# A change to a kernel

A Trainium2 kernel in raw Bass. Each change is traced through the code before it is run; then its result is given, and at the end why.

## The inputs

From the reference program:

~~~python
kernel_name = 'mk_gnn_preln_d1_gnn_r8_87a6ae'
_drawn_inputs = setup_inputs
def setup_inputs(seed: int=0):
    np.random.seed(seed)
    _w = jnp.asarray
    def _rec_inputs():
        import jax
        import jax.numpy as jnp
        _gk = jax.random.key(seed)
        x = -0.0005121 + 1.001 * jax.random.normal(jax.random.fold_in(_gk, 1), (6250, 64), jnp.float32)
        src = jax.random.randint(jax.random.fold_in(_gk, 2), (200000,), 0, 6250, jnp.int32)
        dst = jax.random.randint(jax.random.fold_in(_gk, 3), (200000,), 0, 6250, jnp.int32)
        _o = jnp.argsort(dst, stable=True)
        src = src[_o]
        dst = dst[_o]
        edge_attr_64 = -7.08334e-05 + 0.999895 * jax.random.normal(jax.random.fold_in(_gk, 11), (200000, 64), jnp.float32)
        return (x, src, dst, edge_attr_64)
    x, src, dst, edge_attr_64 = _rec_inputs()
    def _L0_gnn_setup():
        import jax, jax.numpy as jnp
        import numpy as np
        N_BONDS = 6250
        N_EDGES = 75000
        BOND_DIM = 64
        SPH_DIM = 64
        UNITS = 64
        key = jax.random.key(seed)
        k1, k2, k3, k4, k5 = jax.random.split(key, 5)
        bond_features = jax.random.normal(k1, (N_BONDS, BOND_DIM), dtype=jnp.float32)
        edges_sph_features = jax.random.normal(k2, (N_EDGES, SPH_DIM), dtype=jnp.float32)
        seg = jnp.sort(jax.random.randint(k3, (N_EDGES,), 0, N_BONDS, dtype=jnp.int32))
        nbr = jax.random.randint(k4, (N_EDGES,), 0, N_BONDS, dtype=jnp.int32)
        edges_neighbor = jnp.stack([seg, nbr], axis=1)
        kernel = jax.random.normal(k5, (BOND_DIM + SPH_DIM, UNITS), dtype=jnp.float32) * 0.05
        bias = jnp.zeros((UNITS,), dtype=jnp.float32)
        return {'bond_features': bond_features, 'edges_sph_features': edges_sph_features, 'edges_neighbor': edges_neighbor, 'kernel': kernel, 'bias': bias}
    _L0_gnn_all = _L0_gnn_setup()
    _L0_gnn_in = {k: v for k, v in _L0_gnn_all.items() if k in ('kernel', 'bias')}
    del _L0_gnn_all
    return {'x': x, 'src': src, 'dst': dst, 'edge_attr_64': edge_attr_64, 'L0_gnn_kernel': _L0_gnn_in['kernel'], 'L0_gnn_bias': _L0_gnn_in['bias']}
def setup_inputs(seed=0):
    import zlib
    import numpy as np
    out = dict(_drawn_inputs(seed))
    spreads = {'L0_gnn_bias': (0.0, 0.426)}
    factors = {}
    for name, (base, spread) in spreads.items():
        noise = np.random.default_rng([zlib.crc32(name.encode()), seed]).standard_normal(out[name].shape)
        drawn = base * np.exp(spread * noise) if base else spread * noise
        out[name] = jnp.asarray(drawn.astype(out[name].dtype))
    for name, factor in factors.items():
        out[name] = (out[name] * factor).astype(out[name].dtype)
    return out
~~~

## The kernel

This version passes the check below. Lines that stand in the diff are not repeated here, as marked.

~~~python
import concourse.bass as bass
# ... lines 2 to 21 stand in the diff
    assert CHUNKS % 2 == 1 and REST_P * CHUNK_J == N_EDGES - CHUNKS * CHUNK
    ctx = ExitStack()
    with ctx:
        def sb(name, shape, dt):
            return ctx.enter_context(nc.sbuf_tensor(name, shape, dt))
        def pb(name, shape, dt):
# ... lines 28 to 34 stand in the diff
        before = sb("before", [P, P], fp32)
        iota_span = sb("iota_span", [P, SPAN], fp32)
        spare_row = sb("spare_row", [P, 1], fp32)
        ones = sb("ones", [P, 1], fp32)
# ... lines 39 to 44 stand in the diff
        cur = [sb(f"cur{b}", [P, 4, CHUNK_J], fp32) for b in range(2)]
        same = sb("same", [P, CHUNK_J, P], fp32)
        earlier = sb("earlier", [P, CHUNK_J, P], fp32)
        dup = sb("dup", [P, CHUNK_J], fp32)
# ... lines 49 to 97 stand in the diff
        ln_std = sem("ln_std")
        h_ready = sem("h_ready")
# ... lines 100 to 105 stand in the diff
        turned_kept = sem("turned_kept")
        covered = sem("covered")
        total = sem("total")
        bad_ready = sem("bad_ready")
        z_landed = [sem(f"z_landed{b}") for b in range(2)]
        w_landed = [sem(f"w_landed{b}") for b in range(2)]
        cur_ready = sem("cur_ready")
        span_ready = sem("span_ready")
        t_ready = sem("t_ready")
        m_ready = sem("m_ready")
        z_ready = sem("z_ready")
        z_kept = sem("z_kept")
# ... lines 118 to 125 stand in the diff
        f_clamped = sem("f_clamped")
        f_inside = sem("f_inside")
        f_outside = sem("f_outside")
        f_rows = sem("f_rows")
        f_masked = sem("f_masked")
        f_t = sem("f_t")
        f_m = sem("f_m")
        f_earlier = sem("f_earlier")
        f_dup = sem("f_dup")
        f_move = sem("f_move")
        f_to = sem("f_to")
        f_y = sem("f_y")
        f_kept = sem("f_kept")
        f_added = sem("f_added")
        F_ALL = 16 * CHUNK_J
        stored = sem("stored")
        full = CHUNKS * CHUNK
        dst_c = dst[0:full].rearrange("(c e) -> c e", e=CHUNK)
# ... lines 144 to 163 stand in the diff
                with eng.Fori(1, CHUNKS) as c:
                    body(c, P)
                body(CHUNKS, REST_P)
        groups = ((0, P), (1, CHUNKS + 1 - P))
# ... lines 168 to 183 stand in the diff
                c = turn * 2 + b
                until(sp, z_ready, 2 * (c - 1))
                piece = attr_rest if n == REST_P else attr_c[c, :, :, :]
                sp.dma_start(z[b][0:n, :, 0:F], piece).then_inc(z_landed[b], 16)
            def load_run(turn, b, n):
                c = turn * 2 + b
                base = sp.value_load(base_row[0:1, bass.ds(c, 1)], min_val=0, max_val=N_NODES - SPAN)
                until(sp, y_ready, c - 1)
                sp.dma_start(w_rows[b][F:Z_COLS, :], hw_dram[bass.ds(base, SPAN), :]).then_inc(w_landed[b], 16)
# ... lines 193 to 233 stand in the diff
            nc.gpsimd.memset(src_chunk[:, 1, :], -1).then_inc(rest_clear, 1)
            nc.gpsimd.memset(dst_chunk[:, 1, :], -1).then_inc(rest_clear, 1)
            nc.gpsimd.memset(zeros, 0.0).then_inc(zero_ready, 1)
            nc.gpsimd.memset(ones[:, :], 1.0)
            nc.gpsimd.memset(before[:, :], 1.0)
            nc.gpsimd.memset(ident[:, :], 0.0).then_inc(consts, 1)
            pool.wait_ge(consts, 1)
            nc.gpsimd.affine_select(out=ident[:, :], in_=ident[:, :], pattern=[[-1, P]], base=0,
                                    channel_multiplier=1, compare_op=ALU.not_equal, fill=1.0)
            nc.gpsimd.affine_select(out=before[:, :], in_=before[:, :], pattern=[[-1, P]], base=0,
                                    channel_multiplier=1, compare_op=ALU.is_gt, fill=0.0)
            nc.gpsimd.iota(iota_span[:, :], pattern=[[1, SPAN]], base=0, channel_multiplier=0, **pos)
            nc.gpsimd.iota(spare_row[:, :], pattern=[[1, 1]], base=N_NODES, channel_multiplier=1,
                           **pos).then_inc(consts, 1)
            def add(turn, b, n):
# ... lines 249 to 262 stand in the diff
                pool.wait_ge(f_idx, c + 1)
                pool.nop(nofuse=True)
                for j in range(CHUNK_J):
                    nc.gpsimd.indirect_dma_start(
                        out=z[0][0:n, j, 0:F], out_offset=None, in_=hw_dram,
                        in_offset=bass.IndirectOffsetOnAxis(ap=to_row[1][0:n, j:j + 1], axis=0)).then_inc(f_rows, 16)
                pool.wait_ge(f_to, c + 1)
# ... lines 270 to 300 stand in the diff
                    act.wait_ge(z_ready, 2 * c + h + 1)
                    if h == 0:
                        until(act, y_ready, c)
                    nc.scalar.copy(zt[:, h * HALF_J:(h + 1) * HALF_J, 0:n],
# ... lines 305 to 317 stand in the diff
            def link(ins):
# ... lines 319 to 369 stand in the diff
                                      ).then_inc(cur_ready, 1)
            def compare(turn, b, n):
                c = turn * 2 + b
                until(vec, y_ready, c - 1)
                fetch(c, b)
                vec.wait_ge(cur_ready, c + 1)
                until(vec, z_ready, 2 * (c - 1))
                nc.vector.tensor_tensor(
                    z[b][:, :, F:Z_COLS],
                    iota_span[:, :].unsqueeze(1).broadcast_to([P, CHUNK_J, SPAN]),
                    cur[b][:, REL, :].unsqueeze(2).broadcast_to([P, CHUNK_J, SPAN]),
                    ALU.is_equal).then_inc(span_ready, 1)
                until(vec, z_ready, 2 * c)
                for h in range(2):
                    js = slice(h * HALF_J, (h + 1) * HALF_J)
                    vec.wait_ge(t_ready, 2 * c + h + 1)
                    nc.vector.tensor_tensor(same[0:n, js, 0:n], ps_t[0:n, h, :, 0:n],
                                            cur[b][0:n, SRC, js].unsqueeze(2).broadcast_to([n, HALF_J, n]),
                                            ALU.is_equal).then_inc(m_ready, 1)
                vec.wait_ge(m_ready, 2 * c + 2)
                nc.vector.tensor_tensor(earlier[0:n, :, 0:n], same[0:n, :, 0:n],
                                        before[0:n, 0:n].unsqueeze(1).broadcast_to([n, CHUNK_J, n]),
                                        ALU.mult).then_inc(step1, 1)
                vec.wait_ge(step1, c + 1)
                nc.vector.tensor_reduce(dup[0:n, :], earlier[0:n, :, 0:n], AX.X, ALU.add).then_inc(step2, 1)
                vec.wait_ge(step2, c + 1)
# ... lines 396 to 408 stand in the diff
                                      tab[:, bass.ds(c, 1), :, :].rearrange("p c s j -> p (c s j)")
                                      ).then_inc(f_cur, 1)
                vec.wait_ge(f_cur, c + 1)
                nc.vector.tensor_copy(to_row[1][:, :], cur[0][:, DST, :]).then_inc(f_idx, 1)
                rel, outside = cur[0][:, REL, :], cur[1][:, REL, :]
                nc.vector.tensor_scalar(outside, rel, 0.0, SPAN - 1.0, ALU.max, ALU.min).then_inc(f_clamped, 1)
                vec.wait_ge(f_clamped, c + 1)
                nc.vector.tensor_tensor(outside, outside, rel, ALU.is_equal).then_inc(f_inside, 1)
                vec.wait_ge(f_inside, c + 1)
                nc.vector.tensor_scalar(outside, outside, -1.0, 1.0, ALU.mult, ALU.add).then_inc(f_outside, 1)
                vec.wait_ge(f_outside, c + 1)
                vec.wait_ge(f_rows, F_ALL * (c + 1))
                rows = z[0][0:n, :, 0:F]
                nc.vector.tensor_tensor(rows, rows, outside[0:n, :].unsqueeze(2).broadcast_to([n, CHUNK_J, F]),
                                        ALU.mult).then_inc(f_masked, 1)
                vec.wait_ge(f_t, c + 1)
                nc.vector.tensor_tensor(
                    same[0:n, :, 0:n], ps_t[0:n, :, :, 0:n].rearrange("p h k e -> p (h k) e"),
                    cur[0][0:n, SRC, :].unsqueeze(2).broadcast_to([n, CHUNK_J, n]), ALU.is_equal).then_inc(f_m, 1)
                vec.wait_ge(f_m, c + 1)
                nc.vector.tensor_tensor(earlier[0:n, :, 0:n], same[0:n, :, 0:n],
                                        before[0:n, 0:n].unsqueeze(1).broadcast_to([n, CHUNK_J, n]),
                                        ALU.mult).then_inc(f_earlier, 1)
                vec.wait_ge(f_earlier, c + 1)
                nc.vector.tensor_reduce(dup[0:n, :], earlier[0:n, :, 0:n], AX.X, ALU.add).then_inc(f_dup, 1)
                vec.wait_ge(f_dup, c + 1)
                nc.vector.scalar_tensor_tensor(dup[0:n, :], dup[0:n, :], 1.0, cur[0][0:n, AWAY, :], ALU.min,
                                               ALU.mult).then_inc(f_move, 1)
                vec.wait_ge(f_move, c + 1)
# ... lines 438 to 491 stand in the diff
                for h in range(2):
                    until(pe, m_ready, 2 * c + h - 1)
                    pe.nop(nofuse=True)
                    for k in range(HALF_J):
                        j = h * HALF_J + k
                        last = nc.tensor.matmul(ps_t[0:n, h, k, 0:n], cur[b][0:n, SRC, j:j + 1].broadcast_to([n, n]),
                                                ident[0:n, 0:n], start=True, stop=True)
                    last.then_inc(t_ready, 1)
                pe.wait_ge(z_landed[b], 16 * (turn + 1))
                pe.wait_ge(span_ready, c + 1)
                for h in range(2):
                    pe.wait_ge(m_ready, 2 * c + h + 1)
                    until(pe, z_kept, 2 * c + h - 1)
                    pe.nop(nofuse=True)
                    for k in range(HALF_J):
                        j = h * HALF_J + k
                        last = nc.tensor.matmul(ps_z[0:Z_COLS, h, k, 0:n], z[b][0:n, j, :], same[0:n, j, 0:n],
                                                start=True, stop=True)
                    last.then_inc(z_ready, 1)
                pe.wait_ge(w_landed[b], 16 * (turn + 1))
                pe.wait_ge(z_kept, 2 * c + 2)
                until(pe, y_kept, c - 1)
                pe.nop(nofuse=True)
# ... lines 515 to 521 stand in the diff
                for j in range(CHUNK_J):
                    last = nc.tensor.matmul(ps_t[0:n, j // HALF_J, j % HALF_J, 0:n],
                                            cur[0][0:n, SRC, j:j + 1].broadcast_to([n, n]),
                                            ident[0:n, 0:n], start=True, stop=True)
                last.then_inc(f_t, 1)
                pe.wait_ge(f_m, c + 1)
                pe.wait_ge(f_masked, c + 1)
                pe.nop(nofuse=True)
                for j in range(CHUNK_J):
                    last = nc.tensor.matmul(ps_y[0:n, 0, j, :], same[0:n, j, 0:n], z[0][0:n, j, 0:F],
                                            start=True, stop=True)
                last.then_inc(f_y, 1)
            further(pe, multiply_further)
def kernel(**inputs):
    import numpy as _np
    import concourse.bacc as _bacc
    from concourse import mybir as _mybir
    from concourse.bass_utils import run_bass_kernel_spmd as _run
    names = ["x", "src", "dst", "edge_attr_64", "L0_gnn_kernel", "L0_gnn_bias"]
    nc = _bacc.Bacc("TRN2", target_bir_lowering=False, num_devices=1)
    arrays, args = {}, []
    for name in names:
        a = _np.ascontiguousarray(inputs[name])
        arrays[f"in_{name}_dram"] = a
        args.append(nc.dram_tensor(f"in_{name}_dram", a.shape, _mybir.dt.from_np(a.dtype), kind="ExternalInput").ap())
    out = nc.dram_tensor("out_dram", (N_NODES, F), _mybir.dt.float32, kind="ExternalOutput").ap()
    gnn_kernel(nc, *args, out)
    r = _run(nc, [arrays], core_ids=[0])
    return r.results[0]["out_dram"]
~~~

## The check

Each version is built for the chip and then run in the instruction-level simulator with its race detector on. The run must end, and the outputs must be finite and agree with the reference within bounds. A version can fail by a data race, a semaphore race, a deadlock, NaN or inf, wrong values, a read of memory that it has not written, or a refusal by the build. The simulator fills memory that was never written with NaN and refuses most reads of bytes that still belong to an earlier tile.

## Change 1, to the kernel above

~~~diff
--- before.py
+++ after.py
@@ -2,20 +2,25 @@
 from concourse import mybir
 from contextlib import ExitStack
 N_NODES, N_EDGES, F, P = 6250, 200000, 64, 128
-HI = -(-N_NODES // P)
-LAST = N_NODES - (HI - 1) * P
+BLOCKS = -(-N_NODES // P)
+LAST = N_NODES - (P - 1) * BLOCKS
+PARTS = ((0, LAST), (LAST, BLOCKS))
 CHUNK_J = 8
 CHUNK = CHUNK_J * P
 CHUNKS = N_EDGES // CHUNK
 REST_P = (N_EDGES - CHUNKS * CHUNK) // CHUNK_J
 SPAN = 40
 Z_COLS = F + SPAN
-ACCS = 4
-ROUNDS = CHUNK_J // ACCS
 HALF_J = CHUNK_J // 2
 TURNS = (CHUNKS + 1) // 2
 SRC, REL, AWAY, DST = range(4)
-ACC_ROWS = N_NODES + P
+ACCS = CHUNK_J
+FEW = ACCS // 2
+FEW_FROM = 2 * (TURNS - 2)
+HW_ROWS = P * BLOCKS
+ACC_BLOCKS = -(-(N_NODES + P) // P)
+ACC_ROWS = P * ACC_BLOCKS
+GROUPS = -(-BLOCKS // CHUNK_J)
 def gnn_kernel(nc, x, src, dst, attr, kern, bias, out):
     fp32, i32 = mybir.dt.float32, mybir.dt.int32
     ALU, ACT, AX = mybir.AluOpType, mybir.ActivationFunctionType, mybir.AxisListType
@@ -28,7 +33,7 @@
             return ctx.enter_context(nc.psum_tensor(name, shape, dt))
         def sem(name):
             return ctx.enter_context(nc.semaphore(name))
-        xres = sb("xres", [P, HI, F], fp32)
+        xres = sb("xres", [P, BLOCKS, F], fp32)
         tab = sb("tab", [P, CHUNKS + 1, 4, CHUNK_J], fp32)
         base_row = sb("base_row", [1, CHUNKS + 1], i32)
         ident = sb("ident", [P, P], fp32)
@@ -39,6 +44,7 @@
         w_h = sb("w_h", [F, F], fp32)
         bias_b = sb("bias_b", [P, F], fp32)
         cover = sb("cover", [P, 3], fp32)
+        base_b = sb("base_b", [P, CHUNKS + 1], fp32)
         bad = sb("bad", [1, 1], i32)
         z = [sb(f"z{b}", [P, CHUNK_J, Z_COLS], fp32) for b in range(2)]
         w_rows = [sb(f"w_rows{b}", [Z_COLS, F], fp32) for b in range(2)]
@@ -49,49 +55,46 @@
         zt = sb("zt", [Z_COLS, CHUNK_J, P], fp32)
         y = [sb(f"y{b}", [P, CHUNK_J, F], fp32) for b in range(2)]
         to_row = [sb(f"to_row{b}", [P, CHUNK_J], i32) for b in range(2)]
-        acc_in = sb("acc_in", [P, 8, HI, F], fp32)
-        zeros = acc_in[:, 0, :, :]
-        ln = acc_in[:, 1, :, :]
-        ln_sq = acc_in[:, 2, :, :]
+        acc_in = sb("acc_in", [P, ACCS, BLOCKS, F], fp32)
+        slot_pairs = acc_in[:, :, :, :].rearrange("p (s a) b f -> p s (a b f)", a=2)
+        zeros = slot_pairs[:, 0, 0:ACC_BLOCKS * F].rearrange("p (b f) -> p b f", f=F)
+        ln = acc_in[:, 2, :, :]
+        ln_sq = acc_in[:, 3, :, :]
         hw = acc_in[:, 3, :, :]
-        ht = acc_in[0:F, 4:6, :, :].rearrange("p a b c -> p (a b c)")[:, 0:HI * P]
-        chunk_rows = acc_in[:, 6:8, :, :].rearrange("p a b c -> p (a b c)")
-        dst_chunk = chunk_rows[:, 0:2 * CHUNK].bitcast(i32).rearrange("p (g e) -> p g e", e=CHUNK)
-        src_chunk = chunk_rows[:, 2 * CHUNK:4 * CHUNK].bitcast(i32).rearrange("p (g e) -> p g e", e=CHUNK)
+        ht = slot_pairs[0:F, 2, 0:BLOCKS * P]
+        dst_chunk = slot_pairs[:, 3, 0:2 * CHUNK].bitcast(i32).rearrange("p (g e) -> p g e", e=CHUNK)
+        src_chunk = slot_pairs[:, 3, 2 * CHUNK:4 * CHUNK].bitcast(i32).rearrange("p (g e) -> p g e", e=CHUNK)
         chunk_f = sb("chunk_f", [P, 2, 2, CHUNK], fp32)
         base_f = sb("base_f", [P, 2], fp32)
-        ln_m = sb("ln_m", [P, HI], fp32)
-        ln_var = sb("ln_var", [P, HI], fp32)
-        ln_rstd = sb("ln_rstd", [P, HI], fp32)
+        ln_m = sb("ln_m", [P, BLOCKS], fp32)
+        ln_var = sb("ln_var", [P, BLOCKS], fp32)
+        ln_rstd = sb("ln_rstd", [P, BLOCKS], fp32)
         ps_t = pb("ps_t", [P, 2, HALF_J, P], fp32)
         ps_z = pb("ps_z", [P, 2, HALF_J, P], fp32)
         ps_y = pb("ps_y", [P, 2, CHUNK_J, F], fp32)
         ps_p = pb("ps_p", [P, 2, 512], fp32)
         acc = [nc.dram_tensor(f"acc{j}", [ACC_ROWS, F], fp32, kind="Internal").ap() for j in range(ACCS)]
-        hw_dram = nc.dram_tensor("hw_dram", [N_NODES, F], fp32, kind="Internal").ap()
-        base_b = sb("base_b", [P, CHUNKS + 1], fp32)
+        hw_dram = nc.dram_tensor("hw_dram", [HW_ROWS, F], fp32, kind="Internal").ap()
         in_run = chunk_f[:, :, :, :].rearrange("p a b c -> p (a b c)")[:, 0:(CHUNKS + 1) * CHUNK_J].rearrange(
             "p (c j) -> p c j", j=CHUNK_J)
-        def turned_bank(i):
-            t = (ps_t, ps_z)[i % 2]
-            return t[:, :, :, :].rearrange("p a b c -> p (a b) c")
+        in_ps_t, in_ps_z = (t[:, :, :, :].rearrange("p a b c -> p (a b) c") for t in (ps_t, ps_z))
+        in_ps_p = ps_p[:, :, :].rearrange("p a (b c) -> p (a b) c", c=P)
         def ps_y_bank(i):
             return ps_y[:, i, :, :].rearrange("p j f -> p (j f)")
-        chunk_in = sem("chunk_in")
-        hw_part = sem("hw_part")
+        chunk_in = [sem(f"chunk_in{g}") for g in range(2)]
+        rest_clear = sem("rest_clear")
         base_turned = sem("base_turned")
-        step1, step2, step3 = sem("earlier_ready"), sem("dup_ready"), sem("move_ready")
-        rest_clear = sem("rest_clear")
-        base_in = sem("base_in")
+        base_kept = sem("base_kept")
         base_ready = sem("base_ready")
         x_clear = sem("x_clear")
-        x_in = sem("x_in")
+        x_in = [sem(f"x_in{i}") for i in range(2)]
         w_in = sem("w_in")
         bias_in = sem("bias_in")
         zero_ready = sem("zero_ready")
-        zeroed = [sem(f"zeroed{j}") for j in range(ACCS)]
+        zeroed = [sem(f"zeroed{a}") for a in range(ACCS)]
         consts = sem("consts")
         dve = sem("dve")
+        step1, step2, step3 = sem("earlier_ready"), sem("dup_ready"), sem("move_ready")
         ln_centred = sem("ln_centred")
         ln_squared = sem("ln_squared")
         ln_var_ready = sem("ln_var_ready")
@@ -100,6 +103,7 @@
         ht_ready = sem("ht_ready")
         ht_kept = sem("ht_kept")
         hw_ready = sem("hw_ready")
+        hw_kept = sem("hw_kept")
         hw_stored = sem("hw_stored")
         rows_ready = sem("rows_ready")
         turned = sem("turned")
@@ -118,8 +122,8 @@
         y_ready = sem("y_ready")
         y_kept = sem("y_kept")
         row_ready = sem("row_ready")
-        added = [sem(f"added{j}") for j in range(ACCS)]
-        acc_landed = [sem(f"acc_landed{j}") for j in range(ACCS)]
+        added = [sem(f"added{a}") for a in range(ACCS)]
+        acc_landed = [[sem(f"acc_landed{a}_{i}") for i in range(2)] for a in range(ACCS)]
         out_ready = sem("out_ready")
         f_cur = sem("f_cur")
         f_idx = sem("f_idx")
@@ -144,20 +148,33 @@
         src_c = src[0:full].rearrange("(c e) -> c e", e=CHUNK)
         attr_c = attr[0:full, :].rearrange("(c p j) f -> c p j f", p=P, j=CHUNK_J)
         attr_rest = attr[full:N_EDGES, :].rearrange("(p j) f -> p j f", j=CHUNK_J)
-        def blocks_of(t):
-            return t[0:(HI - 1) * P, :].rearrange("(b p) f -> p b f", p=P), t[(HI - 1) * P:N_NODES, :]
+        def rows_of(t, part):
+            b0, b1 = part
+            most = t[0:(P - 1) * BLOCKS, :].rearrange("(p b) f -> p b f", b=BLOCKS)[:, b0:b1, :]
+            if b0 >= LAST:
+                return most, None
+            return most, t[(P - 1) * BLOCKS + b0:N_NODES, :].rearrange("(p b) f -> p b f", p=1)
+        def adds_before(a, c):
+            if not isinstance(c, int) or c <= FEW_FROM:
+                return c
+            return FEW_FROM + (c - FEW_FROM) * (ACCS // FEW if a < FEW else 0)
         def until(eng, semaphore, value):
             if not isinstance(value, int) or value > 0:
                 eng.wait_ge(semaphore, value)
-        def chunks(eng, body):
+        def chunks(eng, body, between_turns=None):
             body(0, 0, P)
             body(0, 1, P)
-            with eng.Fori(1, TURNS - 1) as turn:
+            if between_turns:
+                between_turns()
+            with eng.Fori(1, TURNS - 2) as turn:
                 body(turn, 0, P)
                 body(turn, 1, P)
+            body(TURNS - 2, 0, P)
+            body(TURNS - 2, 1, P)
             body(TURNS - 1, 0, P)
             body(TURNS - 1, 1, REST_P)
         def further(eng, body):
+            eng.wait_ge(bad_ready, 1)
             unfit = eng.value_load(bad[0:1, 0:1], min_val=0, max_val=1)
             with eng.If(unfit > 0):
                 body(0, P)
@@ -168,16 +185,14 @@
         block = ctx.enter_context(nc.Block())
         @block.sync
         def _(sp):
+            pairs = ((src_chunk, src, src_c), (dst_chunk, dst, dst_c))
+            for rows, arr, arr_c in pairs:
+                sp.dma_start(rows[:, 0, :], arr_c[0:P, :]).then_inc(chunk_in[0], 16)
             sp.wait_ge(rest_clear, 2)
-            for rows, arr, arr_c in ((src_chunk, src, src_c), (dst_chunk, dst, dst_c)):
-                sp.dma_start(rows[:, 0, :], arr_c[0:P, :]).then_inc(chunk_in, 16)
-                sp.dma_start(rows[0:CHUNKS - P, 1, :], arr_c[P:CHUNKS, :]).then_inc(chunk_in, 16)
+            for rows, arr, arr_c in pairs:
+                sp.dma_start(rows[0:CHUNKS - P, 1, :], arr_c[P:CHUNKS, :]).then_inc(chunk_in[1], 16)
                 sp.dma_start(rows[CHUNKS - P:CHUNKS - P + 1, 1, 0:N_EDGES - full],
-                             arr[full:N_EDGES].rearrange("(a e) -> a e", a=1)).then_inc(chunk_in, 16)
-            with nc.allow_non_contiguous_dma(reason="one word per chunk"):
-                sp.dma_start(base_row[0:1, 0:CHUNKS], dst_c[:, 0:1].rearrange("c a -> a c")).then_inc(base_in, 16)
-            sp.dma_start(base_row[0:1, CHUNKS:CHUNKS + 1],
-                         dst[full:full + 1].rearrange("(a e) -> a e", a=1)).then_inc(base_in, 16)
+                             arr[full:N_EDGES].rearrange("(a e) -> a e", a=1)).then_inc(chunk_in[1], 16)
             for b in range(2):
                 sp.dma_start(w_rows[b][0:F, :], kern[F:2 * F, :]).then_inc(w_in, 16)
             def load_attr(turn, b, n):
@@ -193,41 +208,46 @@
             def load(turn, b, n):
                 load_attr(turn, b, n)
                 load_run(turn, b, n)
+            def zero(a):
+                sp.dma_start(acc[a].rearrange("(p b) f -> p b f", p=P), zeros).then_inc(zeroed[a], 16)
             load_attr(0, 0, P)
             load_attr(0, 1, P)
-            for j in range(ACCS):
-                if j == 0:
-                    sp.wait_ge(zero_ready, 1)
-                most = acc[j][0:HI * P, :].rearrange("(p b) f -> p b f", p=P)
-                sp.dma_start(most, zeros).then_inc(zeroed[j], 16)
-                sp.dma_start(acc[j][HI * P:ACC_ROWS, :], zeros[0:ACC_ROWS - HI * P, 0, :]).then_inc(zeroed[j], 16)
-                if j == 0:
-                    sp.wait_ge(hw_part, -(-HI // CHUNK_J))
-                    most, last = blocks_of(hw_dram)
-                    sp.dma_start(most, hw[:, 0:HI - 1, :]).then_inc(hw_stored, 16)
-                    sp.dma_start(last, hw[0:LAST, HI - 1, :]).then_inc(hw_stored, 16)
+            sp.wait_ge(zero_ready, 1)
+            for a in range(FEW):
+                zero(a)
+            sp.wait_ge(hw_kept, GROUPS)
+            sp.dma_start(hw_dram.rearrange("(p b) f -> p b f", p=P), hw).then_inc(hw_stored, 16)
             sp.wait_ge(base_ready, 1)
-            sp.wait_ge(hw_stored, 32)
+            sp.wait_ge(hw_stored, 16)
             load_run(0, 0, P)
             load_run(0, 1, P)
-            with sp.Fori(1, TURNS - 1) as turn:
+            for a in range(FEW, ACCS):
+                zero(a)
+            sp.wait_ge(base_ready, 2)
+            with sp.Fori(1, TURNS - 2) as turn:
                 load(turn, 0, P)
                 load(turn, 1, P)
+            for b in range(2):
+                load(TURNS - 2, b, P)
             load(TURNS - 1, 0, P)
             load(TURNS - 1, 1, REST_P)
+            def read_back(a, part, i=0):
+                b0, b1 = part
+                rows = acc[a][0:HW_ROWS, :].rearrange("(p b) f -> p b f", p=P)
+                sp.dma_start(acc_in[:, a, b0:b1, :], rows[:, b0:b1, :]).then_inc(acc_landed[a][i], 16)
+            for a in range(FEW, ACCS):
+                sp.wait_ge(added[a], 16 * adds_before(a, CHUNKS + 1))
+                read_back(a, (0, BLOCKS))
+            sp.wait_ge(bad_ready, 1)
             unfit = sp.value_load(bad[0:1, 0:1], min_val=0, max_val=1)
             with sp.If(unfit > 0):
                 sp.wait_ge(f_added, F_ALL * (CHUNKS + 1))
-            for j in range(ACCS):
-                sp.wait_ge(added[j], 16 * ROUNDS * (CHUNKS + 1))
-                most, last = blocks_of(acc[j])
-                sp.dma_start(acc_in[:, j, 0:HI - 1, :], most).then_inc(acc_landed[j], 16)
-                sp.dma_start(acc_in[0:LAST, j, HI - 1, :], last).then_inc(acc_landed[j], 16)
-            most, last = blocks_of(out)
-            sp.wait_ge(out_ready, 1)
-            sp.dma_start(most, xres[:, 0:HI - 1, :]).then_inc(stored, 16)
-            sp.dma_start(last, xres[0:LAST, HI - 1, :]).then_inc(stored, 16)
-            sp.wait_ge(stored, 32)
+            for i, part in enumerate(PARTS):
+                for a in range(FEW):
+                    if i == 0:
+                        sp.wait_ge(added[a], 16 * adds_before(a, CHUNKS + 1))
+                    read_back(a, part, i)
+            sp.wait_ge(stored, 16 * 3)
         @block.gpsimd
         def _(pool):
             pos = dict(allow_small_or_imprecise_dtypes=True)
@@ -249,14 +269,15 @@
                 c = turn * 2 + b
                 pool.wait_ge(row_ready, c + 1)
                 pool.wait_ge(y_kept, c + 1)
+                few = isinstance(c, int) and c >= FEW_FROM
                 for j in range(CHUNK_J):
-                    a = j % ACCS
-                    if isinstance(c, int) and c == 0 and j < ACCS:
-                        pool.wait_ge(zeroed[a], 32)
-                    until(pool, added[a], 16 * (ROUNDS * c + j // ACCS))
+                    a = j % FEW if few else j
+                    if isinstance(c, int) and c == 0:
+                        pool.wait_ge(zeroed[a], 16)
+                    until(pool, added[a], 16 * (adds_before(a, c) + (j // FEW if few else 0)))
                     pool.nop(nofuse=True)
                     nc.gpsimd.indirect_dma_start(
-                        out=acc[j % ACCS][:, :], out_offset=bass.IndirectOffsetOnAxis(ap=to_row[b][0:n, j:j + 1], axis=0),
+                        out=acc[a][:, :], out_offset=bass.IndirectOffsetOnAxis(ap=to_row[b][0:n, j:j + 1], axis=0),
                         in_=y[b][0:n, j, :], in_offset=None, compute_op=ALU.add).then_inc(added[a], 16)
             chunks(pool, add)
             def add_further(c, n):
@@ -270,31 +291,35 @@
                 pool.wait_ge(f_kept, c + 1)
                 pool.nop(nofuse=True)
                 for j in range(CHUNK_J):
+                    if j == FEW:
+                        pool.wait_ge(f_added, 16 * FEW + F_ALL * c)
+                        pool.nop(nofuse=True)
                     nc.gpsimd.indirect_dma_start(
-                        out=acc[j % ACCS][:, :], out_offset=bass.IndirectOffsetOnAxis(ap=to_row[0][0:n, j:j + 1], axis=0),
+                        out=acc[j % FEW][:, :], out_offset=bass.IndirectOffsetOnAxis(ap=to_row[0][0:n, j:j + 1], axis=0),
                         in_=y[0][0:n, j, :], in_offset=None, compute_op=ALU.add).then_inc(f_added, 16)
             further(pool, add_further)
         @block.scalar
         def _(act):
-            act.wait_ge(x_clear, 1)
-            most, last = blocks_of(x)
-            act.dma_start(xres[:, 0:HI - 1, :], most).then_inc(x_in, 16)
-            act.dma_start(xres[0:LAST, HI - 1, :], last).then_inc(x_in, 16)
+            for i, (b0, b1) in enumerate(PARTS):
+                most, last = rows_of(x, PARTS[i])
+                if last is None:
+                    act.wait_ge(x_clear, 1)
+                act.dma_start(xres[0:P - 1, b0:b1, :], most).then_inc(x_in[i], 16)
+                if last is not None:
+                    act.dma_start(xres[P - 1:P, b0:b1, :], last).then_inc(x_in[i], 16)
             act.dma_start(w_h[:, :], kern[0:F, :]).then_inc(w_in, 16)
             act.dma_start(bias_b[:, :], bias.rearrange("(a f) -> a f", a=1).broadcast_to([P, F])).then_inc(bias_in, 16)
-            act.wait_ge(ln_centred, 1)
-            nc.scalar.square(ln_sq, ln).then_inc(ln_squared, 1)
-            act.wait_ge(ln_var_ready, 1)
-            nc.scalar.sqrt(ln_rstd[:, :], ln_var[:, :]).then_inc(ln_std, 1)
-            for i, b in enumerate(range(0, HI, HALF_J)):
-                n = min(HALF_J, HI - b)
-                act.wait_ge(ht_ready, i + 1)
-                nc.scalar.copy(ht[:, b * P:(b + n) * P], ps_p[0:F, i % 2, 0:n * P]).then_inc(ht_kept, 1)
-            for i, b in enumerate(range(0, HI, CHUNK_J)):
-                n = min(CHUNK_J, HI - b)
-                act.wait_ge(hw_ready, i + 1)
-                last = nc.scalar.copy(hw[:, b:b + n, :].rearrange("p b f -> p (b f)"), ps_y_bank(i % 2)[:, 0:n * F])
-                last.then_inc(hw_part, 1)
+            for i, (b0, b1) in enumerate(PARTS):
+                act.wait_ge(ln_centred, i + 1)
+                nc.scalar.square(ln_sq[:, b0:b1, :], ln[:, b0:b1, :]).then_inc(ln_squared, 1)
+            for i, (b0, b1) in enumerate(PARTS):
+                act.wait_ge(ln_var_ready, i + 1)
+                nc.scalar.sqrt(ln_rstd[:, b0:b1], ln_var[:, b0:b1]).then_inc(ln_std, 1)
+            for g in range(GROUPS):
+                n = min(CHUNK_J, BLOCKS - g * CHUNK_J)
+                act.wait_ge(ht_ready, g + 1)
+                nc.scalar.copy(ht[:, g * CHUNK_J * P:(g * CHUNK_J + n) * P].rearrange("p (b c) -> p b c", c=P),
+                               (in_ps_p, in_ps_z)[g % 2][0:F, 0:n, :]).then_inc(ht_kept, 1)
             def keep(turn, b, n):
                 c = turn * 2 + b
                 for h in range(2):
@@ -305,13 +330,19 @@
                                    ps_z[0:Z_COLS, h, :, 0:n]).then_inc(z_kept, 1)
                 act.wait_ge(y_ready, c + 1)
                 for a in range(ACCS):
-                    until(act, added[a], 16 * ROUNDS * (c - 1))
+                    until(act, added[a], 16 * adds_before(a, c - 1))
                 nc.scalar.copy(y[b][0:n, :, :], ps_y[0:n, b, :, :]).then_inc(y_kept, 1)
             chunks(act, keep)
             def keep_further(c, n):
                 act.wait_ge(f_y, c + 1)
                 nc.scalar.copy(y[0][0:n, :, :], ps_y[0:n, 0, :, :]).then_inc(f_kept, 1)
             further(act, keep_further)
+            for i, (b0, b1) in enumerate(PARTS):
+                most, last = rows_of(out, PARTS[i])
+                act.wait_ge(out_ready, i + 1)
+                act.dma_start(most, xres[0:P - 1, b0:b1, :]).then_inc(stored, 16)
+                if last is not None:
+                    act.dma_start(last, xres[P - 1:P, b0:b1, :]).then_inc(stored, 16)
         @block.vector
         def _(vec):
             links = [0]
@@ -319,51 +350,59 @@
                 links[0] += 1
                 ins.then_inc(dve, 1)
                 vec.wait_ge(dve, links[0])
-            nc.vector.memset(xres[:, HI - 1, :], 0.0).then_inc(x_clear, 1)
+            nc.vector.memset(xres[:, LAST:BLOCKS, :], 0.0).then_inc(x_clear, 1)
             nc.vector.memset(cover[:, :], 0.0)
-            vec.wait_ge(x_in, 32)
-            link(nc.vector.tensor_reduce(ln_m[:, :], xres[:, :, :], AX.X, ALU.add))
-            link(nc.vector.tensor_scalar(ln_m[:, :], ln_m[:, :], 1.0 / F, None, ALU.mult))
-            nc.vector.tensor_tensor(ln, xres[:, :, :], ln_m[:, :].unsqueeze(2).broadcast_to([P, HI, F]),
-                                    ALU.subtract).then_inc(ln_centred, 1)
-            vec.wait_ge(ln_squared, 1)
-            link(nc.vector.tensor_reduce(ln_var[:, :], ln_sq, AX.X, ALU.add))
-            nc.vector.tensor_scalar(ln_var[:, :], ln_var[:, :], 1.0 / F, 1e-5, ALU.mult,
-                                    ALU.add).then_inc(ln_var_ready, 1)
-            vec.wait_ge(ln_std, 1)
-            link(nc.vector.reciprocal(ln_rstd[:, :], ln_rstd[:, :]))
-            link(nc.vector.tensor_tensor(ln, ln, ln_rstd[:, :].unsqueeze(2).broadcast_to([P, HI, F]), ALU.mult))
-            nc.vector.tensor_scalar(ln, ln, 0.0, None, ALU.max).then_inc(h_ready, 1)
-            vec.wait_ge(base_in, 32)
-            nc.vector.tensor_scalar(base_row[:, :], base_row[:, :], float(N_NODES - SPAN), None,
-                                    ALU.min).then_inc(base_ready, 1)
-            vec.wait_ge(chunk_in, 96)
-            link(nc.vector.tensor_scalar(base_f[:, :], dst_chunk[:, :, 0], float(N_NODES - SPAN), None, ALU.min))
-            for g, n in groups:
+            def of_chunks(g):
+                vec.wait_ge(chunk_in[g], 32 * (g + 1))
+                nc.vector.tensor_scalar(base_f[:, g:g + 1], dst_chunk[:, g, 0:1], float(N_NODES - SPAN), None,
+                                        ALU.min)
                 nc.vector.tensor_copy(chunk_f[:, 0, g, :], src_chunk[:, g, :])
                 nc.vector.tensor_copy(chunk_f[:, 1, g, :], dst_chunk[:, g, :]).then_inc(rows_ready, 1)
+            def fill_tab(g, places):
+                n = groups[g][1]
+                cs = slice(g * P, g * P + n)
+                for q, section in enumerate((SRC, DST)):
+                    vec.wait_ge(turned, 2 * g + q + 1)
+                    nc.vector.tensor_copy(tab[:, cs, section, :].rearrange("p c j -> p j c"),
+                                          places[q][:, :, 0:n]).then_inc(turned_kept, 1)
+                vec.wait_ge(base_turned, g + 1)
+                nc.vector.tensor_copy(base_b[:, cs], (ps_y_bank(0), ps_p[:, 0, :])[g][:, 0:n]).then_inc(base_kept, 1)
+                vec.wait_ge(base_kept, g + 1)
+                vec.wait_ge(turned_kept, 2 * g + 2)
+                nc.vector.tensor_copy(base_row[0:1, cs], base_b[0:1, cs]).then_inc(base_ready, 1)
+                nc.vector.tensor_tensor(tab[:, cs, REL, :], tab[:, cs, DST, :],
+                                        base_b[:, cs].unsqueeze(2).broadcast_to([P, n, CHUNK_J]), ALU.subtract)
+                link(nc.vector.tensor_scalar(tab[:, cs, AWAY, :], tab[:, cs, SRC, :], -1.0, spare_row[:, 0:1],
+                                             ALU.mult, ALU.add))
+            for i, (b0, b1) in enumerate(PARTS):
+                vec.wait_ge(x_in[i], 16 * (2 - i))
+                last = nc.vector.tensor_reduce(ln_m[:, b0:b1], xres[:, b0:b1, :], AX.X, ALU.add)
+            link(last)
+            link(nc.vector.tensor_scalar(ln_m[:, :], ln_m[:, :], 1.0 / F, None, ALU.mult))
+            for b0, b1 in PARTS:
+                nc.vector.tensor_tensor(ln[:, b0:b1, :], xres[:, b0:b1, :],
+                                        ln_m[:, b0:b1].unsqueeze(2).broadcast_to([P, b1 - b0, F]),
+                                        ALU.subtract).then_inc(ln_centred, 1)
+            of_chunks(0)
+            for i, (b0, b1) in enumerate(PARTS):
+                vec.wait_ge(ln_squared, i + 1)
+                link(nc.vector.tensor_reduce(ln_var[:, b0:b1], ln_sq[:, b0:b1, :], AX.X, ALU.add))
+                nc.vector.tensor_scalar(ln_var[:, b0:b1], ln_var[:, b0:b1], 1.0 / F, 1e-5, ALU.mult,
+                                        ALU.add).then_inc(ln_var_ready, 1)
+            of_chunks(1)
+            for i, (b0, b1) in enumerate(PARTS):
+                vec.wait_ge(ln_std, i + 1)
+                link(nc.vector.reciprocal(ln_rstd[:, b0:b1], ln_rstd[:, b0:b1]))
+                nc.vector.scalar_tensor_tensor(ln[:, b0:b1, :], ln[:, b0:b1, :], 0.0,
+                                               ln_rstd[:, b0:b1].unsqueeze(2).broadcast_to([P, b1 - b0, F]),
+                                               ALU.max, ALU.mult).then_inc(h_ready, 1)
             vec.wait_ge(consts, 2)
-            for q, section in enumerate((SRC, DST)):
-                for g, n in groups:
-                    i = 2 * q + g
-                    vec.wait_ge(turned, i + 1)
-                    nc.vector.tensor_copy(tab[:, g * P:g * P + n, section, :].rearrange("p c j -> p j c"),
-                                          turned_bank(i)[:, :, 0:n]).then_inc(turned_kept, 1)
-            vec.wait_ge(base_turned, 1)
-            vec.wait_ge(turned_kept, 4)
-            link(nc.vector.tensor_copy(base_b[:, :], ps_p[:, 0, 0:CHUNKS + 1]))
-            link(nc.vector.tensor_tensor(tab[:, :, REL, :], tab[:, :, DST, :],
-                                         base_b[:, :].unsqueeze(2).broadcast_to([P, CHUNKS + 1, CHUNK_J]),
-                                         ALU.subtract))
-            link(nc.vector.tensor_scalar(tab[:, :, AWAY, :], tab[:, :, SRC, :], -1.0, spare_row[:, 0:1], ALU.mult,
-                                         ALU.add))
-            link(nc.vector.tensor_scalar(in_run, tab[:, :, REL, :], 0.0, SPAN - 1.0, ALU.max, ALU.min))
-            link(nc.vector.tensor_tensor(in_run, in_run, tab[:, :, REL, :], ALU.is_equal))
-            link(nc.vector.tensor_reduce(cover[:, 0:1], in_run[:, 0:CHUNKS, :], AX.XY, ALU.add))
-            link(nc.vector.tensor_reduce(cover[0:REST_P, 1:2], in_run[0:REST_P, CHUNKS, :], AX.X, ALU.add))
-            nc.vector.tensor_reduce(cover[:, 2:3], cover[:, 0:2], AX.X, ALU.add).then_inc(covered, 1)
-            vec.wait_ge(total, 1)
-            nc.vector.tensor_scalar(bad[0:1, 0:1], ps_p[0:1, 1, 0:1], N_EDGES - 0.5, None, ALU.is_lt).then_inc(bad_ready, 1)
+            fill_tab(0, (in_ps_t, in_ps_z))
+            for g in range(GROUPS):
+                n = min(CHUNK_J, BLOCKS - g * CHUNK_J)
+                vec.wait_ge(hw_ready, g + 1)
+                nc.vector.tensor_copy(hw[:, g * CHUNK_J:g * CHUNK_J + n, :].rearrange("p b f -> p (b f)"),
+                                      ps_y_bank(g % 2)[:, 0:n * F]).then_inc(hw_kept, 1)
             def fetch(c, b):
                 nc.vector.tensor_copy(cur[b][:, :, :].rearrange("p s j -> p (s j)"),
                                       tab[:, bass.ds(c, 1), :, :].rearrange("p c s j -> p (c s j)")
@@ -396,13 +435,32 @@
                 nc.vector.scalar_tensor_tensor(dup[0:n, :], dup[0:n, :], 1.0, cur[b][0:n, AWAY, :], ALU.min,
                                                ALU.mult).then_inc(step3, 1)
                 for a in range(ACCS):
-                    until(vec, added[a], 16 * ROUNDS * (c - 1))
+                    until(vec, added[a], 16 * adds_before(a, c - 1))
                 vec.wait_ge(step3, c + 1)
                 nc.vector.tensor_tensor(to_row[b][0:n, :], dup[0:n, :], cur[b][0:n, SRC, :],
                                         ALU.add).then_inc(row_ready, 1)
-            chunks(vec, compare)
-            for j in range(ACCS):
-                vec.wait_ge(added[j], 16 * ROUNDS * (CHUNKS + 1))
+            def finish_tab():
+                fill_tab(1, (in_ps_p, in_ps_p))
+                link(nc.vector.tensor_scalar(in_run, tab[:, :, REL, :], 0.0, SPAN - 1.0, ALU.max, ALU.min))
+                link(nc.vector.tensor_tensor(in_run, in_run, tab[:, :, REL, :], ALU.is_equal))
+                nc.vector.tensor_reduce(cover[:, 0:1], in_run[:, 0:CHUNKS, :], AX.XY, ALU.add)
+                link(nc.vector.tensor_reduce(cover[0:REST_P, 1:2], in_run[0:REST_P, CHUNKS, :], AX.X, ALU.add))
+                nc.vector.tensor_reduce(cover[:, 2:3], cover[:, 0:2], AX.X, ALU.add).then_inc(covered, 1)
+                vec.wait_ge(bias_in, 16)
+                link(nc.vector.tensor_tensor(xres[:, :, :], xres[:, :, :],
+                                             bias_b[:, :].unsqueeze(1).broadcast_to([P, BLOCKS, F]), ALU.add))
+            chunks(vec, compare, finish_tab)
+            vec.wait_ge(total, 1)
+            nc.vector.tensor_scalar(bad[0:1, 0:1], ps_p[0:1, 1, 0:1], N_EDGES - 0.5, None,
+                                    ALU.is_lt).then_inc(bad_ready, 1)
+            def take_in(a, part):
+                b0, b1 = part
+                return nc.vector.tensor_tensor(xres[:, b0:b1, :], xres[:, b0:b1, :], acc_in[:, a, b0:b1, :], ALU.add)
+            for a in range(FEW, ACCS):
+                vec.wait_ge(acc_landed[a][0], 16)
+                link(take_in(a, (0, BLOCKS)))
+            for a in range(ACCS):
+                vec.wait_ge(added[a], 16 * adds_before(a, CHUNKS + 1))
             def compare_further(c, n):
                 until(vec, f_added, F_ALL * c)
                 nc.vector.tensor_copy(cur[0][:, :, :].rearrange("p s j -> p (s j)"),
@@ -438,54 +496,56 @@
                 nc.vector.tensor_tensor(to_row[0][0:n, :], dup[0:n, :], cur[0][0:n, SRC, :],
                                         ALU.add).then_inc(f_to, 1)
             further(vec, compare_further)
-            vec.wait_ge(bias_in, 16)
-            link(nc.vector.tensor_tensor(xres[:, :, :], xres[:, :, :],
-                                         bias_b[:, :].unsqueeze(1).broadcast_to([P, HI, F]), ALU.add))
-            for j in range(ACCS):
-                vec.wait_ge(acc_landed[j], 32)
-                most = nc.vector.tensor_tensor(xres[:, 0:HI - 1, :], xres[:, 0:HI - 1, :],
-                                               acc_in[:, j, 0:HI - 1, :], ALU.add)
-                last = nc.vector.tensor_tensor(xres[0:LAST, HI - 1, :], xres[0:LAST, HI - 1, :],
-                                               acc_in[0:LAST, j, HI - 1, :], ALU.add)
-                if j == ACCS - 1:
-                    last.then_inc(out_ready, 1)
-                else:
-                    link(last)
+            for i, part in enumerate(PARTS):
+                for a in range(FEW):
+                    vec.wait_ge(acc_landed[a][i], 16)
+                    last = take_in(a, part)
+                    if a == FEW - 1:
+                        last.then_inc(out_ready, 1)
+                    else:
+                        link(last)
         @block.tensor
         def _(pe):
             pe.wait_ge(consts, 2)
-            for q in range(2):
-                for g, n in groups:
-                    i = 2 * q + g
-                    pe.wait_ge(rows_ready, g + 1)
-                    until(pe, turned_kept, i - 1)
+            def turn_tab(g, places):
+                n = groups[g][1]
+                pe.wait_ge(rows_ready, g + 1)
+                for q in range(2):
+                    if g == 1 and q == 1:
+                        pe.wait_ge(turned_kept, 3)
                     for j in range(CHUNK_J):
                         last = nc.tensor.transpose(
-                            turned_bank(i)[:, j, 0:n],
+                            places[q][:, j, 0:n],
                             chunk_f[0:n, q, g, :].rearrange("c (p j) -> c j p", j=CHUNK_J)[:, j, :], ident[0:n, 0:n])
                     last.then_inc(turned, 1)
-            for g, n in groups:
-                last = nc.tensor.matmul(ps_p[:, 0, g * P:g * P + n], base_f[0:n, g:g + 1].broadcast_to([n, P]),
-                                        ident[0:n, 0:n], start=True, stop=True)
-            last.then_inc(base_turned, 1)
-            pe.wait_ge(covered, 1)
-            nc.tensor.matmul(ps_p[0:1, 1, 0:1], cover[:, 2:3], ones[:, :], start=True, stop=True).then_inc(total, 1)
-            pe.wait_ge(bad_ready, 1)
-            pe.wait_ge(h_ready, 1)
-            for i, b in enumerate(range(0, HI, HALF_J)):
-                until(pe, ht_kept, i - 1)
-                for k in range(min(HALF_J, HI - b)):
-                    last = nc.tensor.transpose(ps_p[0:F, i % 2, k * P:(k + 1) * P], ln[:, b + k, :], ident[:, :])
-                last.then_inc(ht_ready, 1)
+                if g == 1:
+                    pe.wait_ge(turned_kept, 4)
+                nc.tensor.matmul((ps_y_bank(0), ps_p[:, 0, :])[g][:, 0:n], base_f[0:n, g:g + 1].broadcast_to([n, P]),
+                                 ident[0:n, 0:n], start=True, stop=True).then_inc(base_turned, 1)
+            turn_tab(0, (in_ps_t, in_ps_z))
             pe.wait_ge(w_in, 48)
-            pe.wait_ge(ht_kept, -(-HI // HALF_J))
-            for i, b in enumerate(range(0, HI, CHUNK_J)):
-                until(pe, hw_part, i - 1)
-                for k in range(min(CHUNK_J, HI - b)):
-                    last = nc.tensor.matmul(ps_y_bank(i % 2)[:, k * F:(k + 1) * F], ht[:, (b + k) * P:(b + k + 1) * P],
-                                            w_h[:, :], start=True, stop=True)
-                last.then_inc(hw_ready, 1)
-            pe.wait_ge(hw_part, -(-HI // CHUNK_J))
+            for g in range(GROUPS + 1):
+                if g < GROUPS:
+                    until(pe, ht_kept, g - 1)
+                    if g == 1:
+                        pe.wait_ge(turned_kept, 2)
+                    for b in range(g * CHUNK_J, min((g + 1) * CHUNK_J, BLOCKS)):
+                        if b in (0, LAST):
+                            pe.wait_ge(h_ready, 1 if b == 0 else 2)
+                        last = nc.tensor.transpose((in_ps_p, in_ps_z)[g % 2][0:F, b - g * CHUNK_J, :], ln[:, b, :],
+                                                   ident[:, :])
+                    last.then_inc(ht_ready, 1)
+                if g > 0:
+                    pe.wait_ge(ht_kept, g)
+                    until(pe, hw_kept, g - 2)
+                    if g == 1:
+                        pe.wait_ge(base_kept, 1)
+                    for b in range((g - 1) * CHUNK_J, min(g * CHUNK_J, BLOCKS)):
+                        k = b - (g - 1) * CHUNK_J
+                        last = nc.tensor.matmul(ps_y_bank((g - 1) % 2)[:, k * F:(k + 1) * F], ht[:, b * P:(b + 1) * P],
+                                                w_h[:, :], start=True, stop=True)
+                    last.then_inc(hw_ready, 1)
+            pe.wait_ge(hw_kept, GROUPS)
             def multiply(turn, b, n):
                 c = turn * 2 + b
                 pe.wait_ge(cur_ready, c + 1)
@@ -515,7 +575,10 @@
                 for j in range(CHUNK_J):
                     last = nc.tensor.matmul(ps_y[0:n, b, j, :], zt[:, j, 0:n], w_rows[b][:, :], start=True, stop=True)
                 last.then_inc(y_ready, 1)
-            chunks(pe, multiply)
+            chunks(pe, multiply, lambda: turn_tab(1, (in_ps_p, in_ps_p)))
+            pe.wait_ge(covered, 1)
+            pe.wait_ge(base_kept, 2)
+            nc.tensor.matmul(ps_p[0:1, 1, 0:1], cover[:, 2:3], ones[:, :], start=True, stop=True).then_inc(total, 1)
             def multiply_further(c, n):
                 pe.wait_ge(f_cur, c + 1)
                 pe.nop(nofuse=True)
~~~

### Trace

**Step 1. The diff in order.**
- Constants: BLOCKS = 49, LAST = 6250 − 127·49 = 27, PARTS = (0,27),(27,49), ACCS = 8, FEW = 4, TURNS = 98, FEW_FROM = 192, HW_ROWS = 6272, ACC_BLOCKS = 50, ACC_ROWS = 6400, GROUPS = 7.
- Buffers: `acc_in` views are moved, and `in_ps_t`, `in_ps_z`, `in_ps_p` are named. `base_b` is only moved.
- Semaphores: `chunk_in`, `x_in` and `acc_landed` are split; `base_kept` and `hw_kept` are new.
- Helpers: `rows_of`, `adds_before`, and `chunks` with a hook and one more unrolled turn.
- sync: early loads, zeroing in two halves, early read-back of acc 4..7.
- gpsimd: eight accumulators, then four from chunk 192.
- scalar: x, squares and roots by part; ht copies; output stores.
- vector: norm by part, `fill_tab`, hw copies, `finish_tab`, `take_in`.
- tensor: `turn_tab`, interleaved transposes and matmuls, late `total`.

**Step 2. Views of acc_in.** A slot is 49·64 = 3136 words and a pair is 6272. `zeros` takes 3200 words, all of slot 0 and 64 words of slot 1. `ln` is slot 2, `ln_sq` and `hw` are slot 3. `ht` takes 49·128 = 6272 words, exactly slots 4 and 5. The chunk rows take 4096 words of slots 6 and 7. Nothing live overlaps except `ln_sq` and `hw`. The vector engine writes hw only after it has waited `ln_squared` 2 and linked both reductions of `ln_sq`. Total bytes of `acc_in` are unchanged.

**Step 3. Chunk loads.** Can the first DMAs, issued before `sp.wait_ge(rest_clear, 2)`, collide with the Pool memsets? They write `rows[:, 0, :]`, while the memsets write `[:, 1, :]`, so the bytes are disjoint. `chunk_in[0]` ends at 32 and `chunk_in[1]` at 4·16 = 64. The waits are `32 * (g + 1)` = 32 and 64. Both are full totals, so no mixture of increments can meet them.

**Step 4. x.** Part 0 loads 127 rows of blocks 0..26 and the last 27 rows into partition 127: 32 increments. Part 1 waits `x_clear` and adds 16. Vector waits `16 * (2 - i)` = 32, 16. Partition 127, blocks 27..48, keeps the zeros of the memset. The part-0 DMA covers other columns than the memset, so it needs no wait.

**Step 5. Norm.** Both `ln_m` reductions precede `link(last)`; the second finishes behind the first on a FIFO queue. ACT squares part i after `ln_centred` i+1. The in-place `scalar_tensor_tensor` on `ln` follows `ln_squared` and `ln_std` waits, so ACT no longer reads that part. max(v,0)·rstd equals max(v·rstd,0) because rstd is positive. Padded rows give 0·316, which is finite.

**Step 6. First table half.** PE sends q=0 to ps_t, q=1 to ps_z, and the base row to ps_y bank 0. Vector waits `turned` 1, 2 and `base_turned` 1. Every one of the 128 output partitions holds base_f[k], so `base_b[0:1, cs]` is a true copy for `base_row`. REL and AWAY are computed after `turned_kept` 2 and `base_kept` 1. `base_ready` becomes 1. `of_chunks(1)` writes base_f column 1 and chunk_f group 1, while PE reads column 0 and group 0.

**Step 7. PSUM in the hw loop.** g=0: transposes into ps_p after h_ready 1. g=1: `turned_kept` 2 frees ps_z, then block group 0 goes to ps_y bank 0 after `base_kept` 1. g=2: `ht_kept` 1 frees ps_p, and bank 1 is fresh. g=3: `ht_kept` 2 frees ps_z, and `hw_kept` 1 frees bank 0. Block 27 falls in g=3 and waits h_ready 2. g=6 has one block. g=7: `ht_kept` 7, `hw_kept` 5, last matmul. The Trainium skill's PSUM page says two engines must not meet in one bank and quadrant; every reuse here waits for the reader. `pe.wait_ge(hw_kept, GROUPS)` closes ps_y, and `ht_kept` 7 closes ps_p and ps_z.

**Step 8. Cycle over base_ready 2?** SP waits for it before `Fori(1, TURNS - 2)`. Vector reaches it after chunks 0 and 1. Those need z, w_rows and PE, all loaded earlier, and of ACT's signals PE's chunk 1 needs only `z_kept`. Pool's chunk 0 waits `zeroed[0..7]`, and `zero(4..7)` are issued before SP's wait. Vector's and ACT's added waits at c=1 have value 0. No cycle is left. The store of base_row columns 128..195 is disjoint from the two early loads of columns 0 and 1.

**Step 9. Second table half.** q=0 goes to ps_p and `turned` is 3; q=1 waits `turned_kept` 3, then `turned` is 4; the base matmul waits 4 and `base_turned` is 2. Vector's waits 3, 4, 2 match. `in_run` overlays chunk_f, but all four transpose groups have finished by `turned` 4. `finish_tab` ends with a link, so the loop's `fetch` sees the table. The two `cover` reductions finish in order before the third reads them. `total` writes ps_p after `covered` and `base_kept` 2.

**Step 10. Accumulator counts.** c=0: own j, no earlier add, `zeroed` waited. c=100: wait 1600 on each. c=191: 3056. c=192, unrolled: a=0 waits 16·192, then 16·193 for j=4. c=193 starts at 194, c=195 at 198; the total is 200 for a<4 and 192 for a≥4. Each add waits for its predecessor, which the DMA page demands of accumulating DMAs to the same bytes. Reuse of y and to_row at c=194 waits adds_before(193) = 194 or 192, which covers chunk 192. At c=2 it is 1, covering chunk 0.

**Step 11. hw and acc ranges.** The zero DMA covers 128·50 = 6400 rows; the largest index is 6250 + 127 = 6377. hw_dram is wholly written and `hw_stored` 16 is waited; the furthest run ends at 6250. Row p·49+b is the order in hw, x, acc and out alike.

**Step 12. Read-back.** acc 4..7 are final at 192 adds, since `add_further` now uses `j % FEW`. Their slots 4..7 were last read before `hw_kept` 7 and by the copies behind `rows_ready`. Do slots 0 and 1 still feed a zero DMA? SP has waited on `added[4..7]`, and Pool issued those after `zeroed`, so no. Slot 3's store was waited. In the further path, the j=4 wait of 64 + 128c is met only by all four earlier adds.

**Step 13. Output.** `take_in` calls are linked, and the last of each part raises `out_ready`. ACT stores part 0 while Vector writes part 1's columns, disjoint. `stored` totals 2 + 1 DMAs, 48, as waited. The bias add comes after the last norm read. `bad_ready` is waited before every `value_load`. The semaphore list stays near a hundred.

**Step 14. Weighing.** No fault was found. The riskiest new access is the second-half transpose into ps_p, closed by `pe.wait_ge(turned_kept, 3)` and 4; next is the late zeroing, closed by `pool.wait_ge(zeroed[a], 16)`. What remains is builder rules. The forecast is a pass.

Verdict before the run: it passes the check (chance of passing: 87 in 100).

### Result

The version passed the check.

## Why change 1 passed

A near version failed with a semaphore race:

~~~text
SemaphoreRace: DVE (I-1473) waits for semaphore $162 acc_landed0 >= 16, which can be met by SP (I-264) (incremented it to 16) and also by SP (I-271) (incremented it to 32): on hardware the wait may pass after either.
~~~

From that version to this one:

~~~diff
--- before.py
+++ after.py
@@ -124,5 +124,5 @@
         row_ready = sem("row_ready")
         added = [sem(f"added{a}") for a in range(ACCS)]
-        acc_landed = [sem(f"acc_landed{a}") for a in range(ACCS)]
+        acc_landed = [[sem(f"acc_landed{a}_{i}") for i in range(2)] for a in range(ACCS)]
         out_ready = sem("out_ready")
         f_cur = sem("f_cur")
@@ -232,8 +232,8 @@
             load(TURNS - 1, 0, P)
             load(TURNS - 1, 1, REST_P)
-            def read_back(a, part):
+            def read_back(a, part, i=0):
                 b0, b1 = part
                 rows = acc[a][0:HW_ROWS, :].rearrange("(p b) f -> p b f", p=P)
-                sp.dma_start(acc_in[:, a, b0:b1, :], rows[:, b0:b1, :]).then_inc(acc_landed[a], 16)
+                sp.dma_start(acc_in[:, a, b0:b1, :], rows[:, b0:b1, :]).then_inc(acc_landed[a][i], 16)
             for a in range(FEW, ACCS):
                 sp.wait_ge(added[a], 16 * adds_before(a, CHUNKS + 1))
@@ -247,5 +247,5 @@
                     if i == 0:
                         sp.wait_ge(added[a], 16 * adds_before(a, CHUNKS + 1))
-                    read_back(a, part)
+                    read_back(a, part, i)
             sp.wait_ge(stored, 16 * 3)
         @block.gpsimd
@@ -458,5 +458,5 @@
                 return nc.vector.tensor_tensor(xres[:, b0:b1, :], xres[:, b0:b1, :], acc_in[:, a, b0:b1, :], ALU.add)
             for a in range(FEW, ACCS):
-                vec.wait_ge(acc_landed[a], 16)
+                vec.wait_ge(acc_landed[a][0], 16)
                 link(take_in(a, (0, BLOCKS)))
             for a in range(ACCS):
@@ -499,5 +499,5 @@
             for i, part in enumerate(PARTS):
                 for a in range(FEW):
-                    vec.wait_ge(acc_landed[a], 16 * (i + 1))
+                    vec.wait_ge(acc_landed[a][i], 16)
                     last = take_in(a, part)
                     if a == FEW - 1:
~~~

The weak place is the read-back of accumulators 0 to 3, two DMAs each as before, but now with a wait for each part instead of one wait for the full total. SP issues part 0 for `a` = 0 to 3, then part 1, and waits for no landing in between. Vector must start `take_in(a, part)` for part 0 while part 1 may be in flight.

The line that keeps this right is `acc_landed = [[sem(f"acc_landed{a}_{i}") for i in range(2)] for a in range(ACCS)]`. With it, `read_back(a, part, i)` increments `acc_landed[a][i]`, and `vec.wait_ge(acc_landed[a][i], 16)` waits for the one DMA that filled those columns. Accumulators 4 to 7 have a single read-back each and use index 0.

The near version had one semaphore per accumulator and waited for `16 * (i + 1)`. Its message names DVE's wait `acc_landed0 >= 16`, which SP (I-264) or SP (I-271) can meet; likely these are the part 0 and part 1 reads of accumulator 0.

The rule behind the message: an increment that a wait does not count, but that could help to meet it instead of one that it counts, must be ordered after the wait or after the increments that it counts. The Trainium skill's DMA page gives the ground: a DMA's 16 is counted by engines that finish independently, so two DMAs in flight on one semaphore can reach 16 before the first has landed. On a chip the near version could add stale `acc_in` columns (not run).

The trace in hindsight. The forecast was right. One sentence is too wide: step 13 says that `bad_ready` is waited before every `value_load`, but that holds only for the loads of `bad`; the `value_load` of `base_row` in `load_run` is guarded by `base_ready`. No single step decided it: steps 2 to 13 closed most of the real risks, with the PSUM reuse in step 7, the possible cycle in step 8 and the accumulator counts in step 10 the hardest. The place where the near version broke was left open. Step 3 applied the right test to `chunk_in`, but steps 12 and 13 never quote `acc_landed`, though it stands in the printed lines, and step 14 ranks the transposes into `ps_p` as riskiest. The pass settles, for the simulator, the doubt left in step 14: builder rules.

To carry over. When a change splits one DMA into parts so that a consumer can start after the first, check that parts in flight together have separate completion semaphores, or that the consumer waits only for their full total.
